# Nyquist-row products moved to GpSimd, one-time bf16 casts moved to ScalarE, and inverse transforms and residual adds rescheduled one group later

A Trainium2 kernel in raw Bass, reviewed for correctness before it was run.

## The reference

~~~python
import numpy as np
import jax
import jax.numpy as jnp
def _softmax(x, axis=-1):
    return jax.nn.softmax(x, axis=axis)
def _gelu(x):
    return jax.nn.gelu(x, approximate=True)
def _silu(x):
    return jax.nn.silu(x)
def _sigmoid(x):
    return jax.nn.sigmoid(x)
def _layernorm(x, axis=-1, eps=1e-05):
    m = jnp.mean(x, axis=axis, keepdims=True)
    v = jnp.var(x, axis=axis, keepdims=True)
    return (x - m) / jnp.sqrt(v + eps)
def _scatter_add(tgt, idx, src, axis=0):
    return tgt.at[idx].add(src)
def _segment_sum(src, seg, n):
    return jax.ops.segment_sum(src, seg, n)
kernel_name = 'mk_xattn_ffn_d1_seqx_r8_371e19'
def setup_inputs(seed: int=0):
    np.random.seed(seed)
    _w = jnp.asarray
    def _rec_inputs():
        import jax
        import jax.numpy as jnp
        _rk = jax.random.key(seed)
        x = 7.22e-05 + 1 * jax.random.normal(jax.random.fold_in(_rk, 1), (32, 64, 128), jnp.float32)
        _lenS = 64 - jax.random.randint(jax.random.fold_in(_rk, 7), (32,), 0, max(1, 64 // 4) + 1, jnp.int32)
        _lenS2 = 64 - jax.random.randint(jax.random.fold_in(_rk, 8), (32,), 0, max(1, 64 // 4) + 1, jnp.int32)
        _ctx_1024P = jax.random.normal(jax.random.fold_in(_rk, 11), (32, 16, 128), jnp.float32)
        _ctx_1024c = jax.random.dirichlet(jax.random.fold_in(_rk, 511), 0.3 * jnp.ones((16,), jnp.float32), (32, 64))
        _ctx_1024t = jnp.einsum('bsk,bkd->bsd', _ctx_1024c, _ctx_1024P)
        _ctx_1024t = _ctx_1024t * jax.lax.rsqrt(jnp.mean(jnp.square(_ctx_1024t)) + 1e-12) * 0.953939
        ctx_1024 = 4.13588e-05 + 0.999923 * (_ctx_1024t + 0.3 * jax.random.normal(jax.random.fold_in(_rk, 611), (32, 64, 128), jnp.float32))
        return (x, ctx_1024)
    x, ctx_1024 = _rec_inputs()
    def _L0_xattn_setup():
        import jax, jax.numpy as jnp
        import numpy as np
        R = 3.9
        STRENGTH = 0.1
        N_ITER = 10
        I0 = 1.0
        OMEGA = 1.0
        KWAVE = 2.0
        ALPHA_BASE = 1.0
        LC = 0.5
        DE = 2.0
        CHIRP_N = 1
        AMIN = 0.1
        AMAX = 3.0
        FD = 1.5
        T = 0.0
        ATT_ALPHA = 1.5
        EPS = 1e-10
        FCI = 0.7
        STAB = 0.8
        DEMAND = 0.6
        BASE = 0.5
        SENS = 1.0
        DECAY = 0.1
        B, S, D4 = (4, 256, 128)
        def hamilton(a, b):
            aw, ax, ay, az = jnp.split(a, 4, axis=-1)
            bw, bx, by, bz = jnp.split(b, 4, axis=-1)
            w = aw * bw - ax * bx - ay * by - az * bz
            x = aw * bx + ax * bw + ay * bz - az * by
            y = aw * by - ax * bz + ay * bw + az * bx
            z = aw * bz + ax * by - ay * bx + az * bw
            return jnp.concatenate([w, x, y, z], axis=-1)
        key = jax.random.key(seed)
        ks = jax.random.split(key, 8)
        sc = 0.02
        return {'query': jax.random.normal(ks[0], (B, S, D4), jnp.float32), 'memory': jax.random.normal(ks[1], (B, S, D4), jnp.float32), 'Wq': jax.random.normal(ks[2], (D4, D4), jnp.float32) * sc, 'bq': jnp.zeros((D4,), jnp.float32), 'Wk': jax.random.normal(ks[3], (D4, D4), jnp.float32) * sc, 'bk': jnp.zeros((D4,), jnp.float32), 'Wv': jax.random.normal(ks[4], (D4, D4), jnp.float32) * sc, 'bv': jnp.zeros((D4,), jnp.float32)}
    _L0_xattn_all = _L0_xattn_setup()
    _L0_xattn_in = {k: v for k, v in _L0_xattn_all.items() if k in ('Wq', 'bq', 'Wk', 'bk', 'Wv', 'bv')}
    del _L0_xattn_all
    def _L0_ffn_setup():
        import jax, jax.numpy as jnp
        import numpy as np
        D_MODEL = 128
        NUM_EXPERTS = 8
        TOP_K = 2
        B, S = (1, 256)
        key = jax.random.key(seed)
        ks = jax.random.split(key, 8)
        sd = 1.0 / np.sqrt(D_MODEL)
        x = jax.random.normal(ks[0], (B, S, D_MODEL), dtype=jnp.float32)
        gate_w = jax.random.normal(ks[1], (D_MODEL, NUM_EXPERTS), dtype=jnp.float32) * sd
        gate_b = jnp.zeros((NUM_EXPERTS,), dtype=jnp.float32)
        w1 = jax.random.normal(ks[2], (NUM_EXPERTS, D_MODEL, 8 * D_MODEL), dtype=jnp.float32) * sd
        b1 = jnp.zeros((NUM_EXPERTS, 8 * D_MODEL), dtype=jnp.float32)
        w2 = jax.random.normal(ks[3], (NUM_EXPERTS, 4 * D_MODEL, D_MODEL), dtype=jnp.float32) * (1.0 / np.sqrt(4 * D_MODEL))
        b2 = jnp.zeros((NUM_EXPERTS, D_MODEL), dtype=jnp.float32)
        return {'x': x, 'gate_w': gate_w, 'gate_b': gate_b, 'w1': w1, 'b1': b1, 'w2': w2, 'b2': b2}
    _L0_ffn_all = _L0_ffn_setup()
    _L0_ffn_in = {k: v for k, v in _L0_ffn_all.items() if k in ('gate_w', 'gate_b', 'w1', 'b1', 'w2', 'b2')}
    del _L0_ffn_all
    return {'x': x, 'ctx_1024': ctx_1024, 'L0_xattn_Wq': _L0_xattn_in['Wq'], 'L0_xattn_bq': _L0_xattn_in['bq'], 'L0_xattn_Wk': _L0_xattn_in['Wk'], 'L0_xattn_bk': _L0_xattn_in['bk'], 'L0_xattn_Wv': _L0_xattn_in['Wv'], 'L0_xattn_bv': _L0_xattn_in['bv'], 'L0_ffn_gate_w': _L0_ffn_in['gate_w'], 'L0_ffn_gate_b': _L0_ffn_in['gate_b'], 'L0_ffn_w1': _L0_ffn_in['w1'], 'L0_ffn_b1': _L0_ffn_in['b1'], 'L0_ffn_w2': _L0_ffn_in['w2'], 'L0_ffn_b2': _L0_ffn_in['b2']}
def reference(x, ctx_1024, L0_xattn_Wq, L0_xattn_bq, L0_xattn_Wk, L0_xattn_bk, L0_xattn_Wv, L0_xattn_bv, L0_ffn_gate_w, L0_ffn_gate_b, L0_ffn_w1, L0_ffn_b1, L0_ffn_w2, L0_ffn_b2):
    import jax
    import jax.numpy as jnp
    def _L0_xattn_ref(query, memory, Wq, bq, Wk, bk, Wv, bv):
        import jax, jax.numpy as jnp
        import numpy as np
        R = 3.9
        STRENGTH = 0.1
        N_ITER = 10
        I0 = 1.0
        OMEGA = 1.0
        KWAVE = 2.0
        ALPHA_BASE = 1.0
        LC = 0.5
        DE = 2.0
        CHIRP_N = 1
        AMIN = 0.1
        AMAX = 3.0
        FD = 1.5
        T = 0.0
        ATT_ALPHA = 1.5
        EPS = 1e-10
        FCI = 0.7
        STAB = 0.8
        DEMAND = 0.6
        BASE = 0.5
        SENS = 1.0
        DECAY = 0.1
        B, S, D4 = (4, 256, 128)
        def hamilton(a, b):
            aw, ax, ay, az = jnp.split(a, 4, axis=-1)
            bw, bx, by, bz = jnp.split(b, 4, axis=-1)
            w = aw * bw - ax * bx - ay * by - az * bz
            x = aw * bx + ax * bw + ay * bz - az * by
            y = aw * by - ax * bz + ay * bw + az * bx
            z = aw * bz + ax * by - ay * bx + az * bw
            return jnp.concatenate([w, x, y, z], axis=-1)
        s = jax.nn.sigmoid(jnp.linalg.norm(query, axis=-1))
        for _ in range(N_ITER):
            s = R * s * (1.0 - s)
        q = query * (1.0 + STRENGTH * (s[..., None] - 0.5))
        seq = q.shape[1]
        alpha = float(np.clip(ALPHA_BASE * (1.0 + LC * (FD - DE) / DE), AMIN, AMAX))
        beta = 2 * CHIRP_N + 1 - 2 * FD
        lam = jnp.arange(seq, dtype=q.dtype) / seq
        wave = I0 * jnp.sin(OMEGA * T + alpha * lam) * jnp.cos(OMEGA * T - KWAVE * lam + beta * lam ** 2)
        q = q * (1.0 + 0.1 * wave[None, :, None])
        dop = (1 - DECAY) * BASE + DECAY * jax.nn.sigmoid(jnp.float32(FCI * SENS))
        ser = (1 - DECAY) * BASE + DECAY * jax.nn.sigmoid(jnp.float32(STAB * SENS))
        nor = (1 - DECAY) * BASE + DECAY * jax.nn.sigmoid(jnp.float32(DEMAND * SENS))
        mem = memory * (0.4 * dop + 0.3 * ser + 0.3 * nor)
        Q = q @ Wq.T + bq
        K = mem @ Wk.T + bk
        V = mem @ Wv.T + bv
        Qf = jnp.fft.fft(Q, axis=-2)
        Kf = jnp.fft.fft(K, axis=-2)
        Vf = jnp.fft.fft(V, axis=-2)
        kidx = jnp.arange(seq, dtype=jnp.float32)
        filt = jnp.exp(1j * ATT_ALPHA * jnp.arctan(jnp.log(kidx + EPS)))[None, :, None]
        QK = hamilton(Qf * filt, Kf * filt)
        QKV = hamilton(QK, Vf * filt)
        attended = jnp.fft.ifft(QKV, axis=-2).real.astype(query.dtype)
        return attended
    def _L0_ffn_ref(x, gate_w, gate_b, w1, b1, w2, b2):
        import jax, jax.numpy as jnp
        import numpy as np
        D_MODEL = 128
        NUM_EXPERTS = 8
        TOP_K = 2
        B, S = (1, 256)
        gate_logits = jnp.einsum('bsd,de->bse', x, gate_w) + gate_b
        weights, indices = jax.lax.top_k(gate_logits, TOP_K)
        weights = jax.nn.softmax(weights, axis=-1)
        h = jnp.einsum('bsd,edh->ebsh', x, w1) + b1[:, None, None, :]
        xh, gh = jnp.split(h, 2, axis=-1)
        act = jax.nn.silu(gh) * xh
        out_e = jnp.einsum('ebsf,efd->ebsd', act, w2) + b2[:, None, None, :]
        out_e = jnp.transpose(out_e, (1, 2, 0, 3))
        sel = jnp.take_along_axis(out_e, indices[..., None], axis=2)
        return jnp.sum(sel * weights[..., None], axis=2)
    x = x + _L0_xattn_ref(_layernorm(x, axis=-1), ctx_1024, L0_xattn_Wq, L0_xattn_bq, L0_xattn_Wk, L0_xattn_bk, L0_xattn_Wv, L0_xattn_bv)
    x = x + _L0_ffn_ref(_layernorm(x, axis=-1), L0_ffn_gate_w, L0_ffn_gate_b, L0_ffn_w1, L0_ffn_b1, L0_ffn_w2, L0_ffn_b2)
    return x
_drawn_inputs = setup_inputs
def setup_inputs(seed=0):
    import zlib
    import numpy as np
    out = dict(_drawn_inputs(seed))
    spreads = {'L0_xattn_bq': (0.0, 0.1),
     'L0_xattn_bk': (0.0, 0.1),
     'L0_xattn_bv': (0.0, 0.1),
     'L0_ffn_gate_b': (0.0, 0.8),
     'L0_ffn_b1': (0.0, 0.8),
     'L0_ffn_b2': (0.0, 2.0)}
    factors = {'L0_ffn_gate_w': 3.343, 'L0_ffn_w1': 2.751, 'L0_ffn_w2': 2.906}
    for name, (base, spread) in spreads.items():
        noise = np.random.default_rng([zlib.crc32(name.encode()), seed]).standard_normal(out[name].shape)
        drawn = base * np.exp(spread * noise) if base else spread * noise
        out[name] = jnp.asarray(drawn.astype(out[name].dtype))
    for name, factor in factors.items():
        out[name] = (out[name] * factor).astype(out[name].dtype)
    return out
~~~

## The kernel before

This version passed the check below.

Parts that the change does not touch are left out, as marked.

~~~python
from contextlib import ExitStack
import numpy as np
import concourse.bass as bass
from concourse import mybir
F32 = mybir.dt.float32
F32R = mybir.dt.float32r
BF16 = mybir.dt.bfloat16
I32 = mybir.dt.int32
ALU = mybir.AluOpType
ACT = mybir.ActivationFunctionType
AX = mybir.AxisListType.X
P = 128
BATCH, SEQ, D = 32, 64, 128
TOK = BATCH * SEQ
NT = TOK // P
G = NT // 2
SLOTS = SEQ // 2
E = 8
FF = 512
FC = FF // P
CH = 2
XT = 256
MAX_TILES = (CH * TOK - E) // XT + E
HALVES = XT // P
AHEAD = 3
NCOL = HALVES * (MAX_TILES + AHEAD)
HOT_STARTS = (0, NT // 4, NT // 2, NT - NT // 4, NT - NT // 8)
HOT_PARTS = tuple(zip(HOT_STARTS, HOT_STARTS[1:] + (NT,)))
QUAD = D // 4
TURNS = (range(0, 4), range(4, 8), range(8, 12), range(12, 14), range(14, NT))
NEG = -3.0e38
LN_EPS = 1e-5
BACK = ((0, 3), (3, 8), (8, 13), (13, NT))
LOGISTIC_R, LOGISTIC_N = 3.9, 10
NYQ_SCALE = float(np.exp(3j * 1.5 * np.arctan(np.log(SLOTS + 1e-10))).real) / SEQ
BF16_ONE = 0x3F80
_W = [("ident", 128), ("fwd", 2 * 128), ("alt", 2 * 2), ("wave", 1), ("dc", 3 * 128),
# ... lines 38 to 43 left out
NCONST = _at
NFIRST = COL["inv"][0]
FROM_RE = {(0, 0, 0): (0, 1), (0, 0, 1): (2, 1), (1, 0, 0): (2, -1), (1, 0, 1): (0, 1),
           (0, 1, 0): (1, 1), (0, 1, 1): (3, 1), (1, 1, 0): (3, 1), (1, 1, 1): (1, -1)}
FROM_IM = {(0, 0, 0): (1, -1), (0, 0, 1): (3, -1), (1, 0, 0): (3, -1), (1, 0, 1): (1, 1),
           (0, 1, 0): (0, 1), (0, 1, 1): (2, 1), (1, 1, 0): (2, -1), (1, 1, 1): (0, 1)}
def constants():
# ... lines 51 to 82 left out
    put("wave", np.tile(1.0 + 0.1 * wave, 2))
# ... lines 84 to 86 left out
    put("iota", np.tile(np.arange(P), (P, 1)))
    put("pcol", np.arange(P)[:, None] + P * np.arange(CH)[None, :])
    put("rev", np.tile(E - np.arange(E), (P, 1)))
    put("steps", np.tile(XT * np.arange(E), (P, 1)))
# ... lines 91 to 104 left out
class Steps:
    def __init__(self, eng, sem):
        self.eng, self.sem, self.n, self.base = eng, sem, 0, 0
    def done(self, ins):
        ins.then_inc(self.sem, 1)
        self.n += 1
    def settle(self):
        self.eng.wait_ge(self.sem, self.base + self.n)
    def enter(self, at, per_body):
        self.start, self.per_body = self.n, per_body
# ... lines 115 to 118 left out
def build(nc, x, ctx_in, wq, bq, wk, bk, wv, bv, gate_w, gate_b, w1, b1, w2, b2, cst, nyq, out, mem_scale):
    xn_dram = nc.dram_tensor("xn_rows", [TOK, D], F32, kind="Internal").ap()
    y_rows = CH * TOK + P * NCOL
    y_dram = nc.dram_tensor("y_rows", [y_rows, D], F32, kind="Internal").ap()
    tiles = lambda ap: ap.rearrange("(t p) d -> p t d", p=P)
    x_t, ctx_t, out_t, xn_t = tiles(x), tiles(ctx_in), tiles(out), tiles(xn_dram)
    with ExitStack() as ctx:
        def sb(name, shape, dt=F32):
            return ctx.enter_context(nc.sbuf_tensor(name, shape, dt))
        def sem(name):
            return ctx.enter_context(nc.semaphore(name))
# ... lines 130 to 155 left out
        b2_sb = sb("b2_sb", [P, E, D])
        b1_col = sb("b1_col", [P, E * 2 * FC])
        stats = sb("stats", [P, NT, 6])
        tok = sb("tok", [P, 16, NT])
        spec = sb("spec", [P, 2, 2, 2, P])
        spec_n = sb("spec_n", [P, 2, BATCH])
        q_basis = sb("q_basis", [P, 2, 256])
        prod1 = sb("prod1", [P, 4, 256])
        half1 = sb("half1", [P, 4, 128])
        prod2 = sb("prod2", [P, 4, 256])
        half2 = sb("half2", [P, 4, 128])
        mat = sb("mat", [P, 2, 2, 64])
        mat2 = sb("mat2", [P, 2, 2, 64])
        sums = sb("sums", [P, 2, 14 * QUAD])
        q_n = sb("q_n", [BATCH, 128])
        prod_n = sb("prod_n", [BATCH, 2, 256])
        half_n = sb("half_n", [BATCH, 2, 128])
        mat_n = sb("mat_n", [BATCH, 2, 64])
        sums_n = sb("sums_n", [BATCH, 2, 64])
        nyq_parts = sb("nyq_parts", [P, 2, 64], BF16)
        nyq_mid = sb("nyq_mid", [BATCH, 2, 64], BF16)
        nyq_rest = sb("nyq_rest", [BATCH, 2, 64])
        logit = sb("logit", [P, NT, E])
        logit2 = sb("logit2", [P, NT, E])
        rt = sums[:].rearrange("p a b -> p (a b)")[:, 0:6 * NT * E].rearrange("p (n t e) -> p n t e", n=6, e=E)
        hot = sb("hot", [P, CH, NT, E])
        chosen = sb("chosen", [P, E, NT])
        ranks = sb("ranks", [P, E, NT])
        slot_e = sb("slot_e", [P, E, NT])
        ex = sb("ex", [P, 10, E])
        ex2 = sb("ex2", [P, E, E])
        rowsum = sb("rowsum", [P, E], BF16)
        tri_b = sb("tri_b", [P, P], BF16)
        ones_b = sb("ones_b", [P, P], BF16)
        bounds = sb("bounds", [P, E], I32)
        slot = sb("slot", [P, CH * NT])
# ... lines 192 to 211 left out
        bank = ctx.enter_context(nc.psum_tensor("bank", [P, 8, 512], F32))
        def C(name, rows=P):
            return const[0:rows, COL[name][0]:COL[name][1]]
        def mat_steps(half, m2):
            h = half[:].rearrange("p (i q) (r c d) -> p i q r c d", i=2, r=2, d=QUAD)
            m = m2[:].rearrange("p i r (c d) -> p i (r c) d", d=QUAD)
            return ((m[:, 0, 0:2], h[:, 0, 0, 0], h[:, 0, 1, 1], ALU.subtract),
                    (m[:, 0, 2:4], h[:, 0, 0, 1, ::-1], h[:, 0, 1, 0, ::-1], ALU.add),
                    (m[:, 1, 2:4], h[:, 1, 0, 1], h[:, 1, 1, 0], ALU.add),
                    (m[:, 1, 0], h[:, 1, 0, 0, 1], h[:, 1, 1, 1, 1], ALU.subtract),
                    (m[:, 1, 1], h[:, 1, 1, 1, 0], h[:, 1, 0, 0, 0], ALU.subtract))
        def sum_steps(m2, s):
            n0, n1 = (m2[:, i].rearrange("p r (c d) -> p (r c) d", d=QUAD) for i in range(2))
            at = s.rearrange("p (n d) -> p n d", d=QUAD)
            pairs = lambda n: n.rearrange("p (r c) d -> p r c d", r=2)
            add = s[:, 0:6 * QUAD].rearrange("p (r c d) -> p r c d", r=2, d=QUAD)[:, :, 0:3:2]
            return ((add, pairs(n0), pairs(n1), ALU.add),
                    (at[:, 6:9:2], n1[:, 0:2], n0[:, 0:2], ALU.subtract),
                    (at[:, 1:8:6][:, ::-1], n0[:, 2:4], n1[:, 2:4], ALU.subtract))
        const_in, rest_in, ctx_in_s, w_in, small_in = (sem(n) for n in ("const_in", "rest_in", "ctx_in", "w_in", "small_in"))
        x_in = [sem(f"x_in{c}") for c in range(2)]
        bias_in, b1_in, w1_hi_ready, w1_ready = (sem(n) for n in ("bias_in", "b1_in", "w1_hi_ready", "w1_ready"))
        w1_in = [sem(f"w1_in{i}") for i in range(4)]
        ident_ready, bias_split, warm_ready, w1_first_hi = (sem(n) for n in ("ident_ready", "bias_split", "warm_ready", "w1_first_hi"))
        w2_in, nyq_in, padded, nyq_split = sem("w2_in"), sem("nyq_in"), sem("padded"), sem("nyq_split")
        w_turned, basis_ready, parts_ready, bias_ready, b1_turned, b1_ready = (
            sem(n) for n in ("w_turned", "basis_ready", "parts_ready", "bias_ready", "b1_turned", "b1_ready"))
        v_step, p_step, a_step = sem("v_step"), sem("p_step"), sem("a_step")
        var_ready, sd_ready, norm_ready, exp_ready, scale_ready = (
            sem(n) for n in ("var_ready", "sd_ready", "norm_ready", "exp_ready", "scale_ready"))
        q_ready, nyq_dft, nyq_spec, nyq_proj, nyq_q, nyq_sums = (
            sem(n) for n in ("q_ready", "nyq_dft", "nyq_spec", "nyq_proj", "nyq_q", "nyq_sums"))
        q_basis_ready, last_sums = sem("q_basis_ready"), sem("last_sums")
        dft_done, spec_ready, qk_done, v_done, prod1_ready, half1_ready, prod2_ready, half2_ready, sums_ready, att_done, x1_ready = (
            sem(n) for n in ("dft_done", "spec_ready", "qk_done", "v_done", "prod1_ready", "half1_ready", "prod2_ready",
                             "half2_ready", "sums_ready", "att_done", "x1_ready"))
        var2_ready, sd2_ready, scale2_ready, xn_ready, xn_out, x1_turned, x1T_ready, gate_done = (
            sem(n) for n in ("var2_ready", "sd2_ready", "scale2_ready", "xn_ready", "xn_out", "x1_turned",
                             "x1T_ready", "gate_done"))
        gap_ready, gap_exp, rowsum_ready, counted, bounds_ready, hot_hi_ready, hot_p_ready, hot_c_ready, hots_ready, listed, rows_ready = (
            sem(n) for n in ("gap_ready", "gap_exp", "rowsum_ready", "counted", "bounds_ready", "hot_hi_ready", "hot_p_ready", "hot_c_ready", "hots_ready",
                             "listed", "rows_ready"))
        gathered = [[sem(f"gathered{par}{h}") for h in range(HALVES)] for par in range(2)]
        scattered = [[sem(f"scattered{par}{h}") for h in range(HALVES)] for par in range(2)]
        x_moved, xT_turned, xT_hi_ready, xT_ready, up_done, silu_ready, act_ready, down_done, y_ready = (
            sem(n) for n in ("x_moved", "xT_turned", "xT_hi_ready", "xT_ready", "up_done", "silu_ready", "act_ready", "down_done", "y_ready"))
        lists_taken = sem("lists_taken")
        y_in_s = [sem(f"y_in{c}") for c in range(4)]
# ... lines 260 to 262 left out
        def _(sp):
# ... lines 264 to 267 left out
            sp.dma_start(w1_pair[0], w1[0:2].rearrange("e d h -> d e h")).then_inc(w1_in[0], 16)
            sp.dma_start(const[:, NFIRST:], cst[:, NFIRST:]).then_inc(rest_in, 16)
            sp.dma_start(nyq_inv, nyq).then_inc(nyq_in, 16)
            def load_w1(i):
                sp.dma_start(w1_pair[i], w1[2 * i:2 * i + 2].rearrange("e d h -> d e h")).then_inc(w1_in[i], 16)
            load_w1(1)
            sp.dma_start(b2_sb[:].rearrange("p e d -> p (e d)"),
                         b2.rearrange("e d -> (e d)").partition_broadcast(P)).then_inc(small_in, 16)
            sp.dma_start(w2_sb[:], w2.rearrange("e (c f) d -> f (e c) d", f=P)).then_inc(w2_in, 16)
            sp.wait_ge(x1_ready, G)
            load_w1(2)
# ... lines 279 to 297 left out
        def _(a):
# ... lines 299 to 301 left out
            for i, b in enumerate((bq, bk, bv)):
                a.dma_start(bias_col[:, i:i + 1], b.unsqueeze(1)).then_inc(bias_in, 16)
            a.dma_start(b1_rows[:], b1.rearrange("e (c f) -> (e c) f", f=P)).then_inc(b1_in, 16)
            a.dma_start(gw_sb[:], gate_w).then_inc(small_in, 16)
# ... lines 306 to 314 left out
            def to_basis(m, table):
                for (r, ri, c), (part, sign) in table.items():
                    at = r * 128 + ri * 64 + c * QUAD
                    nc.scalar.activation(basis[:, :, m, at:at + QUAD], turned[:, :, part * QUAD:(part + 1) * QUAD],
                                         ACT.Copy, scale=float(sign)).then_inc(basis_ready, 1)
            to_basis(0, FROM_RE)
            to_basis(1, FROM_IM)
            def high_part(e):
                if e % 2 == 0:
                    a.wait_ge(w1_in[e // 2], 16)
                nc.scalar.activation(w1_hi[:, e, :], w1_pair[e // 2][:, e % 2, :], ACT.Copy).then_inc(w1_hi_ready, 1)
            a.wait_ge(scale_ready, 1)
            def normalise(tiles):
# ... lines 328 to 330 left out
            def keep_spectra(g, par):
                a.wait_ge(dft_done, g + 1)
                nc.scalar.activation(spec[:, par].rearrange("p s r n -> p (s r n)"), bank[:, par, :],
                                     ACT.Copy).then_inc(spec_ready, 1)
            def keep_q(g, par):
                a.wait_ge(qk_done, g + 1)
                nc.scalar.activation(q_basis[:, par, :], bank[:, 2 + par, 0:256], ACT.Copy).then_inc(q_basis_ready, 1)
            normalise(range(0, 4))
            keep_spectra(0, 0)
            normalise(range(4, 8))
            keep_q(0, 0)
            keep_spectra(1, 1)
            normalise(range(8, 12))
            keep_q(1, 1)
            normalise(range(12, NT))
            keep_spectra(2, 0)
            a.wait_ge(nyq_dft, 1)
            nc.scalar.activation(spec_n[:], bank[:, 7, 0:2 * BATCH], ACT.Copy).then_inc(nyq_spec, 1)
            a.wait_ge(nyq_proj, 1)
            nc.scalar.activation(q_n[:], bank[0:BATCH, 6, 0:128], ACT.Copy).then_inc(nyq_q, 1)
            for e in range(2, 4):
                high_part(e)
            for g in range(2, G - 2):
                keep_q(g, g % 2)
                keep_spectra(g + 1, 1 - g % 2)
            keep_q(G - 2, 0)
            keep_spectra(G - 1, 1)
            keep_q(G - 1, 1)
            nc.scalar.activation(taken_a[:], C("pcol", 1)[:, 0:1], ACT.Sqrt)
            def keep_x1T(n, tiles):
                a.wait_ge(x1_turned, n)
                k = len(tiles)
                nc.scalar.activation(x1T[:, tiles[0]:tiles[0] + k, :].rearrange("p t n -> p (t n)"),
                                     bank[:, x1T_bank(tiles[0]), 0:k * P], ACT.Copy).then_inc(x1T_ready, 1)
            for n, tiles in enumerate(TURNS):
                keep_x1T(n + 1, tiles)
            a.wait_ge(var2_ready, 1)
            nc.scalar.activation(tok[:, 3, :], tok[:, 2, :], ACT.Sqrt).then_inc(sd2_ready, 1)
            a.wait_ge(scale2_ready, 1)
            for t in range(NT):
                nc.scalar.activation(q_sb[:, t, :], x1_sb[:, t, :], ACT.Identity,
# ... lines 372 to 374 left out
            for j in range(CH):
                n = slice(j * NT, (j + 1) * NT)
                a.wait_ge(hot_hi_ready, j + 1)
                nc.scalar.activation(hot_val[:, n, 0, :], hot_hi[:, n], ACT.Copy, scale=C("pcol")[:, j:j + 1]).then_inc(hot_p_ready, 1)
            for t in range(NT):
                nc.scalar.activation(by_choice(hot_val)[:, :, t, 1, :], hot_hi.rearrange("p (j t) c -> p j t c", j=CH)[:, :, t, :],
                                     ACT.Copy, scale=float(t + 1)).then_inc(hot_c_ready, 1)
            for e in range(4, E):
                high_part(e)
            nc.scalar.activation(taken_a[:], C("pcol", 1)[:, 0:1], ACT.Silu)
            def keep_xT_hi(n):
                a.wait_ge(xT_turned, n + 1)
                nc.scalar.activation(xT_hi[:], bank[:, 4, 0:XT], ACT.Copy).then_inc(xT_hi_ready, 1)
            a.wait_ge(bounds_ready, 1)
            ends = [a.value_load(bounds[0:1, e:e + 1], min_val=e + 1, max_val=MAX_TILES) for e in range(E)]
# ... lines 390 to 405 left out
        def _(v):
# ... lines 407 to 432 left out
            for pad in (bbasis[:], nyq_parts[:].rearrange("p q n -> p (q n)")):
                nc.vector.memset(pad, 0.0).then_inc(padded, 1)
            v.wait_ge(padded, 2)
            for c in range(2):
                v.wait_ge(x_in[c], 16)
# ... lines 438 to 441 left out
            v.wait_ge(const_in, 16)
            cp(ident_b[:], C("ident")).then_inc(ident_ready, 1)
            cp(dc9[:].rearrange("p i n -> p (i n)"), C("dc")).then_inc(bias_ready, 1)
            v.wait_ge(var_ready, 1)
            v.wait_ge(sd_ready, 2)
# ... lines 447 to 458 left out
            st.settle()
            stt(tok[:, 10, :], tok[:, 9, :], -1.0, tok[:, 0, :], ALU.mult, ALU.mult).then_inc(scale_ready, 1)
            v.wait_ge(parts_ready, 1)
            parts = bank[0:9, 5, 128:256]
# ... lines 463 to 466 left out
            def low_part(e):
                if e < 2:
                    v.wait_ge(w1_first_hi, e + 1)
                else:
                    v.wait_ge(w1_hi_ready, e - 1)
                tt(w1_lo[:, e, :], w1_pair[e // 2][:, e % 2, :], w1_hi[:, e, :].bitcast(F32), ALU.subtract).then_inc(w1_ready, 1)
            v.wait_ge(w1_in[0], 16)
            for e in range(2):
                cp(w1_hi[:, e, :], w1_pair[0][:, e, :]).then_inc(w1_first_hi, 1)
            for e in range(2):
                low_part(e)
            v.wait_ge(b1_turned, 1)
            cp(b1_col[:], bank[:, 3, 0:E * 2 * FC]).then_inc(b1_ready, 1)
            def multiply(left, right, prod, rows=P):
                n = prod.shape[1]
                for j in range(2):
# ... lines 483 to 487 left out
                return last
            def combine(half, dst):
                h = half[:].rearrange("p (i q) n -> p i q n", i=2)
                st.done(tt(dst[:, :, 0, :], h[:, :, 0, 0:64], h[:, :, 1, 64:128], ALU.subtract))
# ... lines 492 to 501 left out
            def add_halves(prod, half):
                st.done(tt(half[:], prod[:, :, 0:128], prod[:, :, 128:256], ALU.add))
            def stage(g, par, residuals, beside=None):
                qk = bank[:, 2 + par, :].rearrange("p (s n) -> p s n", s=2)
                left = q_basis[:, par, :].rearrange("p (n d) -> p n d", n=4)
                v.wait_ge(q_basis_ready, g + 1)
                multiply(left, qk[:, 1, :], prod1).then_inc(prod1_ready, 1)
                for r, p in residuals:
                    residual(r, p)
                v.wait_ge(prod1_ready, g + 1)
                add_halves(prod1, half1)
                for r, p in residuals:
                    residual_stats(r)
                if beside:
                    beside()
                st.settle()
                combine(half1, mat)
                st.settle()
                if g:
                    v.wait_ge(half2_ready, g)
                v.wait_ge(v_done, g + 1)
                multiply(mat[:].rearrange("p i q d -> p (i q) d"), bank[:, 4 + par, 0:256], prod2).then_inc(prod2_ready, 1)
            stage(0, 0, [])
            stage(1, 1, [])
            def combine_n(dst):
                st.done(tt(half_n[:], prod_n[:, :, 0:128], prod_n[:, :, 128:256], ALU.add))
                st.settle()
                tt(dst[:, 0, :], half_n[:, 0, 0:64], half_n[:, 1, 64:128], ALU.subtract).then_inc(nyq_sums, 1)
                tt(dst[:, 1, :], half_n[:, 0, 64:128], half_n[:, 1, 0:64], ALU.add).then_inc(nyq_sums, 1)
            v.wait_ge(nyq_q, 1)
            st.done(multiply(q_n[:].rearrange("p (n d) -> p n d", n=2), bank[0:BATCH, 6, 256:512], prod_n, BATCH))
            st.settle()
            combine_n(mat_n)
            def nyquist_v():
                v.wait_ge(nyq_sums, 2)
                st.done(multiply(mat_n, bank[0:BATCH, 7, 128:384], prod_n, BATCH))
            stage(2, 0, [], beside=nyquist_v)
            st.settle()
            combine_n(sums_n)
            v.wait_ge(nyq_sums, 4)
            st.done(ts(nyq_parts[0:BATCH], sums_n[:], NYQ_SCALE, None, ALU.mult))
            op(stt, nyq_rest[:], sums_n[:], NYQ_SCALE, nyq_parts[0:BATCH], ALU.mult, ALU.subtract)
            op(cp, nyq_mid[:], nyq_rest[:])
            st.settle()
            cp(nyq_parts[BATCH:2 * BATCH], nyq_mid[:]).then_inc(nyq_split, 1)
            tt(nyq_parts[2 * BATCH:3 * BATCH], nyq_rest[:], nyq_mid[:], ALU.subtract).then_inc(nyq_split, 1)
            stage(3, 1, [(0, 0), (1, 1)])
            v.wait_ge(rest_in, 16)
            st.done(cp(tri_b[:], C("tri")))
            st.done(cp(ones_b[:], C("ones")))
            st.done(cp(iota_b[:], C("iota")))
            for g in range(4, G):
                stage(g, g % 2, [(g - 2, g % 2)])
            v.wait_ge(prod2_ready, G)
            add_halves(prod2, half1)
            st.settle()
            for step in mat_steps(half1, mat):
                st.done(tt(*step))
            st.settle()
            for step in sum_steps(mat, sums[:, 1, 0:9 * QUAD]):
                tt(*step).then_inc(last_sums, 1)
            residual(G - 2, 0)
            residual_stats(G - 2)
            residual(G - 1, 1)
            residual_stats(G - 1)
            st.settle()
            ln_moments(every).then_inc(var2_ready, 1)
            by_tile_e = lambda ap: ap.rearrange("p (t e) -> p t e", e=E)
            over_e = lambda ap: ap.unsqueeze(2).to_broadcast([P, NT, E])
            over_t = lambda ap: ap.unsqueeze(1).to_broadcast([P, NT, E])
            rev = over_t(C("rev"))
            v.wait_ge(gate_done, NT + 1)
            op(tt, logit2[:], over_e(tok[:, 0, :]), over_t(bank[:, 4, NT * E:(NT + 1) * E]), ALU.mult)
            op(tt, logit2[:], by_tile_e(bank[:, 4, 0:NT * E]), logit2[:], ALU.subtract)
            v.wait_ge(var2_ready, 1)
            v.wait_ge(sd2_ready, 1)
            ln_rstd(every)
            st.settle()
            stt(tok[:, 10, :], tok[:, 4, :], -1.0, tok[:, 0, :], ALU.mult, ALU.mult).then_inc(scale2_ready, 1)
            op(tt, logit2[:], logit2[:], over_e(tok[:, 4, :]), ALU.mult)
            v.wait_ge(small_in, 48)
# ... lines 583 to 594 left out
            st.done(tt(chosen[:], by_e(hot[:, 0]), by_e(hot[:, 1]), ALU.add))
            tt(tok[:, 12, :], tok[:, 15, :], tok[:, 11, :], ALU.subtract).then_inc(gap_ready, 1)
            op(nc.vector.tensor_tensor_scan, ranks[:].rearrange("p e t -> p (e t)"), C("reset"),
               chosen[:].rearrange("p e t -> p (e t)"), 0.0, ALU.mult, ALU.add)
            st.settle()
            cp(rowsum[:], ranks[:, :, NT - 1]).then_inc(rowsum_ready, 1)
            v.wait_ge(counted, 1)
            op(cp, ex[:, 0, :], bank[:, 3, E:2 * E])
            op(tt, ex2[:], ex[:, 0, :].unsqueeze(2).to_broadcast([P, E, E]),
               C("steps").unsqueeze(1).to_broadcast([P, E, E]), ALU.is_gt)
            op(nc.vector.tensor_reduce, ex[:, 1, :], ex2[:], AX, ALU.add)
            op(ts, ex[:, 1, :], ex[:, 1, :], 1.0, None, ALU.max)
            op(nc.vector.tensor_tensor_scan, ex[:, 2, :], C("ones")[:, 0:E], ex[:, 1, :], 0.0, ALU.mult, ALU.add)
            op(tt, ex[:, 3, :], ex[:, 2, :], ex[:, 1, :], ALU.subtract)
            cp(bounds[:], ex[:, 2, :]).then_inc(bounds_ready, 1)
            op(stt, ex[:, 4, :], ex[:, 3, :], float(XT), bank[:, 3, 0:E], ALU.mult, ALU.add)
            op(tt, slot_e[:], ranks[:], chosen[:], ALU.subtract)
            op(tt, slot_e[:], slot_e[:], ex[:, 4, :].unsqueeze(2).to_broadcast([P, E, NT]), ALU.add)
            st.settle()
            for j in range(CH):
                st.done(tt(rt[:, 2 + j], hot[:, j], slot_e[:].rearrange("p e t -> p t e"), ALU.mult))
            st.settle()
            for j in range(CH):
                st.done(nc.vector.tensor_reduce(slot[:, j * NT:(j + 1) * NT], rt[:, 2 + j], AX, ALU.add))
            op(cp, slot_i[:, 0, :], slot[:])
            st.settle()
            st.done(ts(slot_i[:, 1, :], slot_i[:, 0, :], 7, None, ALU.logical_shift_right))
            st.done(ts(slot_i[:, 2, :], slot_i[:, 0, :], P - 1, None, ALU.bitwise_and))
            op(cp, slot_f[:], slot_i[:, 1:3, :])
            st.settle()
            for j in range(CH):
                n = slice(j * NT, (j + 1) * NT)
                shape_hi = [P, NT, NCOL]
                tt(hot_hi[:, n], iota_b[:, 0:NCOL].unsqueeze(1).to_broadcast(shape_hi),
                   slot_f[:, 0, n].unsqueeze(2).to_broadcast(shape_hi), ALU.is_equal).then_inc(hot_hi_ready, 1)
            slot_lo = slot_f[:, 1, :].rearrange("p (j t) -> p j t", j=CH)
            for first, end in HOT_PARTS:
                shape_lo = [P, CH, end - first, P]
                tt(hot_lo.rearrange("p (j t) q -> p j t q", j=CH)[:, :, first:end],
                   iota_b[:].unsqueeze(1).unsqueeze(1).to_broadcast(shape_lo),
                   slot_lo[:, :, first:end].unsqueeze(3).to_broadcast(shape_lo), ALU.is_equal).then_inc(hots_ready, 1)
            by_tile = lambda ap: ap.rearrange("p (t h) -> p t h", h=HALVES)
            v.wait_ge(listed, 1)
            op(cp, row[:, 5, :], bank[:, 7, 0:NCOL])
            st.settle()
            st.done(stt(row[:, 0, :], bank[:, 7, NCOL:2 * NCOL], float(P), row[:, 5, :], ALU.mult, ALU.add))
            st.done(ts(row[:, 3, :], row[:, 5, :], float(P), float(-P), ALU.is_ge, ALU.mult))
            op(stt, row[:, 4, :], row[:, 0, :], float(-P), row[:, 3, :], ALU.add, ALU.add)
            st.done(stt(row[:, 1, :], bank[:, 7, NCOL:2 * NCOL], 0.0, C("dummy"), ALU.is_equal, ALU.mult))
            st.settle()
            ts(lists_all[:, 0:MAX_TILES + AHEAD, 0, :], by_tile(row[:, 4, :]), 0.0, None, ALU.max).then_inc(rows_ready, 1)
            op(ts, row[:, 5, :], row[:, 5, :], float(NT), -1.0, ALU.mult, ALU.add)
            op(tt, row[:, 5, :], row[:, 5, :], bank[:, 7, NCOL:2 * NCOL], ALU.add)
            op(stt, row[:, 2, :], row[:, 3, :], (CH * NT - 1.0 / P) / CH, row[:, 5, :], ALU.mult, ALU.add)
            st.settle()
            stt(lists_all[:, AHEAD:, 1, :], by_tile(row[:, 2, :]), float(CH), by_tile(row[:, 1, :]), ALU.mult, ALU.add).then_inc(rows_ready, 1)
            def keep_xT(n):
                v.wait_ge(xT_hi_ready, n + 1)
                tt(xT_lo[:], bank[:, 4, 0:XT], xT_hi[:].bitcast(F32), ALU.subtract).then_inc(xT_ready, 1)
            def move_x(n):
                cp(x_now[:], xg[:, bass.ds(n % 2, 1)].rearrange("p o h d -> p (o h) d")).then_inc(x_moved, 1)
            def end_of(e):
                return v.value_load(bounds[0:1, e:e + 1], min_val=e + 1, max_val=MAX_TILES)
# ... lines 658 to 670 left out
            for e in range(E):
                with v.Fori(ends[e - 1] if e else 0, ends[e]) as t:
# ... lines 673 to 682 left out
                    tt(y_sb[:, bass.ds(t % 2, 1)].rearrange("p o h d -> p (o h) d"), bank[:, 5:7, 0:D],
                       b2_sb[:, e:e + 1, :].to_broadcast([P, HALVES, D]), ALU.add).then_inc(y_ready, 1)
                    for h in range(HALVES):
                        v.wait_ge(gathered[0][h], (t // 2) * 16 + 32)
# ... lines 687 to 706 left out
        def _(p):
# ... lines 708 to 715 left out
            chain(copy, bias_part[:, 0:3], bias_col[:])
            chain(tt, bias_rest[:], bias_col[:], bias_part[:, 0:3], ALU.subtract)
            chain(copy, bias_part[:, 3:6], bias_rest[:])
            st.settle()
            tt(bias_part[:, 6:9], bias_rest[:], bias_part[:, 3:6], ALU.subtract).then_inc(bias_split, 1)
            def finish(g, par):
                p.wait_ge(prod2_ready, g + 1)
                tt(half2[:], prod2[:, :, 0:128], prod2[:, :, 128:256], ALU.add).then_inc(half2_ready, 1)
                p.wait_ge(half2_ready, g + 1)
                for step in mat_steps(half2, mat2):
                    st.done(tt(*step))
                st.settle()
                if g >= 2:
                    p.wait_ge(att_done, g - 1)
                add, sub_re, sub_im = sum_steps(mat2, sums[:, par, 0:9 * QUAD])
                st.done(tt(*add))
                st.done(tt(*sub_re))
                st.settle()
                tt(*sub_im).then_inc(sums_ready, 1)
                p.wait_ge(sums_ready, g + 1)
            for g in range(G - 1):
                finish(g, g % 2)
            for n, (par, h) in enumerate((par, h) for par, h in ((0, 0), (0, 1), (1, 0), (1, 1), (1, 0), (1, 1))):
                at = CH * TOK + P * HALVES * MAX_TILES + 32 * n
                p.dma_start(y_dram[at:at + 32], const[0:32, 0:D]).then_inc(scattered[par][h], 16)
            p.wait_ge(bounds_ready, 1)
            last = p.value_load(bounds[0:1, E - 1:E], min_val=E, max_val=MAX_TILES)
            p.wait_ge(rows_ready, 1)
            def take_waits(cell):
                tt(taken[:, cell:cell + 1], C("pcol", 1)[:, 0:1], C("pcol", 1)[:, 0:1], ALU.add)
            def gather(par, offsets):
                for h in range(HALVES):
                    nc.gpsimd.indirect_dma_start(
                        out=xg[:, par, h, :], out_offset=None, in_=xn_dram,
                        in_offset=bass.IndirectOffsetOnAxis(ap=offsets[:, h:h + 1], axis=0)).then_inc(gathered[par][h], 16)
            def take_lists(t, par, pair):
# ... lines 752 to 757 left out
            def scatter(t, par):
                p.wait_ge(y_ready, t + 2)
                take_waits(1)
                for h in range(HALVES):
                    nc.gpsimd.indirect_dma_start(
                        out=y_dram, out_offset=bass.IndirectOffsetOnAxis(ap=lists_now[:, par, 1, h:h + 1], axis=0),
                        in_=y_sb[:, par, h, :], in_offset=None).then_inc(scattered[par][h], 16)
            p.wait_ge(xn_out, 64)
            gather(0, lists_all[:, 0, 0])
# ... lines 767 to 781 left out
        def _(pe):
# ... lines 783 to 825 left out
            def project(g):
# ... lines 827 to 839 left out
                last.then_inc(v_done, 1)
            def inverse(g):
                if g < G - 1:
                    pe.wait_ge(sums_ready, g + 1)
# ... lines 844 to 849 left out
                for j in range(2):
                    at = bank[:, 6 + g % 2, 128 * j:128 * j + 128]
                    mm(at, inv[:, j, 0], sums[:, g % 2, 0:4 * QUAD], start=True, stop=False, skip_group_check=True)
                    mm(at, inv[:, j, 1], sums[:, g % 2, 5 * QUAD:9 * QUAD], start=False, stop=False, skip_group_check=True)
                    pe.wait_ge(nyq_split, 2)
                    last = mm(at.rearrange("p (q d) -> p q d", q=4), signs[:, (2 * g + j) * P:(2 * g + j + 1) * P],
                              nyq_parts[:].rearrange("p q (c d) -> p c q d", d=QUAD), start=False, stop=True, skip_group_check=True)
# ... lines 857 to 864 left out
            def gate_sum():
                pe.wait_ge(prod2_ready, G - 1)
                pe.wait_ge(small_in, 48)
                mm(bank[:, 4, NT * E:(NT + 1) * E], C("ones"), gw_sb[:], start=True, stop=True).then_inc(gate_done, 1)
            def gate(groups):
                for tiles in groups:
# ... lines 871 to 884 left out
            dft(2)
            nyquist(0, q_sb, range(12, NT)).then_inc(nyq_dft, 1)
            pe.wait_ge(nyq_spec, 1)
            for i in range(3):
                dst = bank[0:BATCH, 6, 256 * i:256 * i + 256] if i < 2 else bank[0:BATCH, 7, 128:384]
                n = 256 if i else 128
                last = mm(dst[:, 0:n], spec_n[:, min(i, 1), :], basis[:, i, 0, 0:n], start=True, stop=True)
            last.then_inc(nyq_proj, 1)
            pe.wait_ge(rest_in, 16)
            pe.wait_ge(nyq_in, 16)
            for g in range(1, G):
                if g + 1 < G:
                    project(g + 1)
                if g + 2 < G:
                    dft(g + 2)
                if g == 2:
                    pe.wait_ge(nyq_sums, 2)
                    inverse(0)
                if g == G - 1:
                    pe.wait_ge(prod1_ready, G - 1)
                    keep_warm(2)
                    turn_x1(TURNS[0:3])
                    gate_sum()
                    gate(TURNS[0:2])
                if g >= 2:
                    inverse(g - 1)
            gate(TURNS[2:3])
            inverse(G - 1)
            pe.wait_ge(prod1_ready, G)
            turn_x1(TURNS[3:4])
            turn_x1(TURNS[4:5])
            gate(TURNS[3:5])
            pe.wait_ge(rowsum_ready, 1)
            mm(bank[:, 3, 0:E], tri_b[:], rowsum[:], start=True, stop=True)
            mm(bank[:, 3, E:2 * E], ones_b[:], rowsum[:], start=True, stop=True).then_inc(counted, 1)
            pe.wait_ge(bounds_ready, 1)
            ends = [pe.value_load(bounds[0:1, e:e + 1], min_val=e + 1, max_val=MAX_TILES) for e in range(E)]
            pe.wait_ge(hot_p_ready, CH)
            for t in range(NT):
                if t in HOT_STARTS:
                    pe.wait_ge(hots_ready, HOT_STARTS.index(t) + 1)
                pe.wait_ge(hot_c_ready, t + 1)
                for j in range(CH):
                    n = j * NT + t
                    last = mm(bank[:, 7, 0:2 * NCOL], hot_lo[:, n, :], hot_val[:, n].rearrange("p a c -> p (a c)"),
                              start=(n == 0), stop=(n == CH * NT - 1))
            last.then_inc(listed, 1)
            def turn_x():
                for h in range(HALVES):
# ... lines 934 to 941 left out
            heat(2)
            pe.wait_ge(w2_in, 16)
            for e in range(E):
                pe.wait_ge(w1_ready, e + 1)
# ... lines 946 to 967 left out
_INS = ["x", "ctx_1024", "L0_xattn_Wq", "L0_xattn_bq", "L0_xattn_Wk", "L0_xattn_bk", "L0_xattn_Wv", "L0_xattn_bv",
        "L0_ffn_gate_w", "L0_ffn_gate_b", "L0_ffn_w1", "L0_ffn_b1", "L0_ffn_w2", "L0_ffn_b2"]
def kernel(**inputs):
# ... lines 971 to 974 left out
    for name in _INS:
# ... lines 976 to 979 left out
        args.append(nc.dram_tensor(f"in_{name}", arr.shape, mybir.dt.from_np(arr.dtype), kind="ExternalInput").ap())
    cst, nyq, mem_scale = constants()
    for name, arr in (("const_table", cst), ("const_nyquist", nyq)):
        arrays[name] = arr
        args.append(nc.dram_tensor(name, arr.shape, F32, kind="ExternalInput").ap())
    out = nc.dram_tensor("out_0", (TOK, D), F32, kind="ExternalOutput").ap()
# ... lines 986 to 989 left out
~~~

## The change

The change takes load off VectorE in the attention pipeline. ScalarE copies the Nyquist K and V projections out of PSUM into a new `kv_n` tile, so GpSimd can form both Nyquist Hamilton products between `finish(1, 1)` and `finish(2, 0)`. VectorE keeps only the split into bf16 parts, placed beside stage 3, and ScalarE makes `tri_b`, `ones_b` and `iota_b`. TensorE issues inverses 0 to 5 one group later so that it does not stall on the Nyquist row, and the residual adds move to stages 4 to 7 to match.

~~~diff
--- before.py
+++ after.py
@@ -167,8 +167,9 @@
         mat = sb("mat", [P, 2, 2, 64])
         mat2 = sb("mat2", [P, 2, 2, 64])
         sums = sb("sums", [P, 2, 14 * QUAD])
         q_n = sb("q_n", [BATCH, 128])
+        kv_n = sb("kv_n", [BATCH, 2, 256])
         prod_n = sb("prod_n", [BATCH, 2, 256])
         half_n = sb("half_n", [BATCH, 2, 128])
         mat_n = sb("mat_n", [BATCH, 2, 64])
         sums_n = sb("sums_n", [BATCH, 2, 64])
@@ -232,9 +233,9 @@
         x_in = [sem(f"x_in{c}") for c in range(2)]
         bias_in, b1_in, w1_hi_ready, w1_ready = (sem(n) for n in ("bias_in", "b1_in", "w1_hi_ready", "w1_ready"))
         w1_in = [sem(f"w1_in{i}") for i in range(4)]
         ident_ready, bias_split, warm_ready, w1_first_hi = (sem(n) for n in ("ident_ready", "bias_split", "warm_ready", "w1_first_hi"))
-        w2_in, nyq_in, padded, nyq_split = sem("w2_in"), sem("nyq_in"), sem("padded"), sem("nyq_split")
+        w2_in, nyq_in, padded, nyq_split, casts_ready = (sem(n) for n in ("w2_in", "nyq_in", "padded", "nyq_split", "casts_ready"))
         w_turned, basis_ready, parts_ready, bias_ready, b1_turned, b1_ready = (
             sem(n) for n in ("w_turned", "basis_ready", "parts_ready", "bias_ready", "b1_turned", "b1_ready"))
         v_step, p_step, a_step = sem("v_step"), sem("p_step"), sem("a_step")
         var_ready, sd_ready, norm_ready, exp_ready, scale_ready = (
@@ -347,13 +348,19 @@
             a.wait_ge(nyq_dft, 1)
             nc.scalar.activation(spec_n[:], bank[:, 7, 0:2 * BATCH], ACT.Copy).then_inc(nyq_spec, 1)
             a.wait_ge(nyq_proj, 1)
             nc.scalar.activation(q_n[:], bank[0:BATCH, 6, 0:128], ACT.Copy).then_inc(nyq_q, 1)
+            nc.scalar.activation(kv_n[:, 0], bank[0:BATCH, 6, 256:512], ACT.Copy).then_inc(nyq_q, 1)
+            nc.scalar.activation(kv_n[:, 1], bank[0:BATCH, 7, 128:384], ACT.Copy).then_inc(nyq_q, 1)
             for e in range(2, 4):
                 high_part(e)
             for g in range(2, G - 2):
                 keep_q(g, g % 2)
                 keep_spectra(g + 1, 1 - g % 2)
+                if g == 3:
+                    a.wait_ge(rest_in, 16)
+                    for dst, name in ((tri_b, "tri"), (ones_b, "ones"), (iota_b, "iota")):
+                        nc.scalar.activation(dst[:], C(name), ACT.Copy).then_inc(casts_ready, 1)
             keep_q(G - 2, 0)
             keep_spectra(G - 1, 1)
             keep_q(G - 1, 1)
             nc.scalar.activation(taken_a[:], C("pcol", 1)[:, 0:1], ACT.Sqrt)
@@ -522,37 +529,20 @@
                 v.wait_ge(v_done, g + 1)
                 multiply(mat[:].rearrange("p i q d -> p (i q) d"), bank[:, 4 + par, 0:256], prod2).then_inc(prod2_ready, 1)
             stage(0, 0, [])
             stage(1, 1, [])
-            def combine_n(dst):
-                st.done(tt(half_n[:], prod_n[:, :, 0:128], prod_n[:, :, 128:256], ALU.add))
+            stage(2, 0, [])
+            def split_nyquist():
+                v.wait_ge(nyq_sums, 4)
+                st.done(ts(nyq_parts[0:BATCH], sums_n[:], NYQ_SCALE, None, ALU.mult))
+                op(stt, nyq_rest[:], sums_n[:], NYQ_SCALE, nyq_parts[0:BATCH], ALU.mult, ALU.subtract)
+                op(cp, nyq_mid[:], nyq_rest[:])
                 st.settle()
-                tt(dst[:, 0, :], half_n[:, 0, 0:64], half_n[:, 1, 64:128], ALU.subtract).then_inc(nyq_sums, 1)
-                tt(dst[:, 1, :], half_n[:, 0, 64:128], half_n[:, 1, 0:64], ALU.add).then_inc(nyq_sums, 1)
-            v.wait_ge(nyq_q, 1)
-            st.done(multiply(q_n[:].rearrange("p (n d) -> p n d", n=2), bank[0:BATCH, 6, 256:512], prod_n, BATCH))
-            st.settle()
-            combine_n(mat_n)
-            def nyquist_v():
-                v.wait_ge(nyq_sums, 2)
-                st.done(multiply(mat_n, bank[0:BATCH, 7, 128:384], prod_n, BATCH))
-            stage(2, 0, [], beside=nyquist_v)
-            st.settle()
-            combine_n(sums_n)
-            v.wait_ge(nyq_sums, 4)
-            st.done(ts(nyq_parts[0:BATCH], sums_n[:], NYQ_SCALE, None, ALU.mult))
-            op(stt, nyq_rest[:], sums_n[:], NYQ_SCALE, nyq_parts[0:BATCH], ALU.mult, ALU.subtract)
-            op(cp, nyq_mid[:], nyq_rest[:])
-            st.settle()
-            cp(nyq_parts[BATCH:2 * BATCH], nyq_mid[:]).then_inc(nyq_split, 1)
-            tt(nyq_parts[2 * BATCH:3 * BATCH], nyq_rest[:], nyq_mid[:], ALU.subtract).then_inc(nyq_split, 1)
-            stage(3, 1, [(0, 0), (1, 1)])
-            v.wait_ge(rest_in, 16)
-            st.done(cp(tri_b[:], C("tri")))
-            st.done(cp(ones_b[:], C("ones")))
-            st.done(cp(iota_b[:], C("iota")))
-            for g in range(4, G):
-                stage(g, g % 2, [(g - 2, g % 2)])
+                cp(nyq_parts[BATCH:2 * BATCH], nyq_mid[:]).then_inc(nyq_split, 1)
+                tt(nyq_parts[2 * BATCH:3 * BATCH], nyq_rest[:], nyq_mid[:], ALU.subtract).then_inc(nyq_split, 1)
+            stage(3, 1, [], beside=split_nyquist)
+            for g, late in zip(range(4, G), ((0, 1), (2,), (3,), (4, 5))):
+                stage(g, g % 2, [(r, r % 2) for r in late])
             v.wait_ge(prod2_ready, G)
             add_halves(prod2, half1)
             st.settle()
             for step in mat_steps(half1, mat):
@@ -621,8 +611,9 @@
             st.done(ts(slot_i[:, 1, :], slot_i[:, 0, :], 7, None, ALU.logical_shift_right))
             st.done(ts(slot_i[:, 2, :], slot_i[:, 0, :], P - 1, None, ALU.bitwise_and))
             op(cp, slot_f[:], slot_i[:, 1:3, :])
             st.settle()
+            v.wait_ge(casts_ready, 3)
             for j in range(CH):
                 n = slice(j * NT, (j + 1) * NT)
                 shape_hi = [P, NT, NCOL]
                 tt(hot_hi[:, n], iota_b[:, 0:NCOL].unsqueeze(1).to_broadcast(shape_hi),
@@ -732,9 +723,29 @@
                 st.done(tt(*sub_re))
                 st.settle()
                 tt(*sub_im).then_inc(sums_ready, 1)
                 p.wait_ge(sums_ready, g + 1)
-            for g in range(G - 1):
+            def product_n(left, right):
+                for j in range(2):
+                    l = left[:, :, j * QUAD:(j + 1) * QUAD].unsqueeze(2).to_broadcast([BATCH, 2, 4, QUAD])
+                    r = right[:, 128 * j:128 * j + 128].rearrange("p (m c) -> p m c", c=QUAD).unsqueeze(
+                        1).to_broadcast([BATCH, 2, 4, QUAD])
+                    st.done(tt(prod_n[:, :, 128 * j:128 * j + 128].rearrange("p n (m c) -> p n m c", c=QUAD), l, r, ALU.mult))
+                st.settle()
+                st.done(tt(half_n[:], prod_n[:, :, 0:128], prod_n[:, :, 128:256], ALU.add))
+                st.settle()
+            def combine_n(dst):
+                tt(dst[:, 0, :], half_n[:, 0, 0:64], half_n[:, 1, 64:128], ALU.subtract).then_inc(nyq_sums, 1)
+                tt(dst[:, 1, :], half_n[:, 0, 64:128], half_n[:, 1, 0:64], ALU.add).then_inc(nyq_sums, 1)
+            finish(0, 0)
+            finish(1, 1)
+            p.wait_ge(nyq_q, 3)
+            product_n(q_n[:].rearrange("p (n d) -> p n d", n=2), kv_n[:, 0])
+            combine_n(mat_n)
+            p.wait_ge(nyq_sums, 2)
+            product_n(mat_n, kv_n[:, 1])
+            combine_n(sums_n)
+            for g in range(2, G - 1):
                 finish(g, g % 2)
             for n, (par, h) in enumerate((par, h) for par, h in ((0, 0), (0, 1), (1, 0), (1, 1), (1, 0), (1, 1))):
                 at = CH * TOK + P * HALVES * MAX_TILES + 32 * n
                 p.dma_start(y_dram[at:at + 32], const[0:32, 0:D]).then_inc(scattered[par][h], 16)
@@ -896,26 +907,28 @@
                 if g + 1 < G:
                     project(g + 1)
                 if g + 2 < G:
                     dft(g + 2)
-                if g == 2:
-                    pe.wait_ge(nyq_sums, 2)
+                if g == 3:
+                    pe.wait_ge(nyq_q, 3)
                     inverse(0)
+                if g >= 3:
+                    inverse(g - 2)
                 if g == G - 1:
                     pe.wait_ge(prod1_ready, G - 1)
                     keep_warm(2)
                     turn_x1(TURNS[0:3])
                     gate_sum()
                     gate(TURNS[0:2])
-                if g >= 2:
-                    inverse(g - 1)
+                    inverse(G - 2)
             gate(TURNS[2:3])
             inverse(G - 1)
             pe.wait_ge(prod1_ready, G)
             turn_x1(TURNS[3:4])
             turn_x1(TURNS[4:5])
             gate(TURNS[3:5])
             pe.wait_ge(rowsum_ready, 1)
+            pe.wait_ge(casts_ready, 3)
             mm(bank[:, 3, 0:E], tri_b[:], rowsum[:], start=True, stop=True)
             mm(bank[:, 3, E:2 * E], ones_b[:], rowsum[:], start=True, stop=True).then_inc(counted, 1)
             pe.wait_ge(bounds_ready, 1)
             ends = [pe.value_load(bounds[0:1, e:e + 1], min_val=e + 1, max_val=MAX_TILES) for e in range(E)]
~~~

## The check

The check is the build for the chip, then a run in the instruction-level simulator with its race detector on. The run must end, and the outputs must be finite and agree with the reference within bounds. The ways it can end:

A. it passes
B. a data race: two accesses to the same memory (SBUF, PSUM or DRAM) that nothing orders, a PSUM bank conflict among them
C. a semaphore race: a wait that different increments can meet, or an increment or clear that is not ordered with a wait and can change what the wait sees
D. deadlock or hang: instructions wait on each other for ever, whether the build finds the cycle, the simulator stops, or the run times out
E. NaN or inf turns up in an output or on the way
F. wrong values: finite, but they differ from the reference by more than the check allows
G. a read of memory that was never written or still holds another tile's data, or an access out of bounds
H. the build refuses the kernel: no space, an operand or instruction that the hardware rules do not allow, or a check of the builder such as low-precision accumulation
I. the chip stops the program with an error

## The review, before the run

Sizes: NT = 16, G = 8, QUAD = 32, BATCH = 32.

**Deadlock across the new order (highest risk).** TensorE now runs inverses 0 and 1 at g=3, 2 at g=4, 3 at g=5, 4 at g=6 and 5 then 6 at g=7. Inverse 7 runs after the loop.
- Inverse 0 needs `nyq_q` 3 from ScalarE and `nyq_split` 2 from stage 3. Stage 3 needs `nyq_sums` 4, which GpSimd produces after `finish(1, 1)`. Neither `finish(0, 0)` nor `finish(1, 1)` waits on `att_done`.
- Stage 3 then waits for `half2_ready` 3. `finish(2)` raises it before its own `p.wait_ge(att_done, g - 1)`, so there is no cycle through inverse 0.
- Stage 4 runs residuals 0 and 1 and needs `att_done` 2, issued at g=3. Project 4, ahead of it on TensorE, needs at most stage 2's buffers.
- Inverse 2 needs `sums_ready` 3, from `finish(2)` after `att_done` 1, and residual 0 from stage 4. Stage 4 needs project 4, issued at g=3.
- Inverses 3, 4 and 5 need residuals 1, 2 and 3, in stages 4, 5 and 6. Those stages need only earlier inverses and projections.
- Stage 7 adds residuals 4 and 5 and needs `att_done` 6. Inverse 5 now precedes `turn_x1(TURNS[0:3])`, so turning tiles 8 to 11 can proceed.

**PSUM banks 6 and 7.** GpSimd cannot reach PSUM (the Trainium skill, "PSUM — Partial Sum Buffer"), and the new products read only `q_n`, `mat_n` and `kv_n` in SBUF. ScalarE makes three copies, each raising `nyq_q`. TensorE's `pe.wait_ge(nyq_q, 3)` comes before inverse 0 (bank 6) and inverse 1 (bank 7), so all Nyquist readers are finished.

**Bank reuse between inverse g and residual g-2 (least trusted).** The wait inside `inverse` is in the omitted lines. In the old schedule `sums_ready` already implied residual g-2 for g = 3 to 6; now it does not. For example, `sums_ready` 4 proves stage 3, while residual 1 is in stage 4. Safety therefore needs another wait that implies residual g-2, such as an explicit `x1_ready` wait. The old code already needed one at g=2, since residual 0 was in stage 3 and `sums_ready` 3 proves only stage 2. A general `g >= 2` wait is the likely form.

**GpSimd chain.** Program order does not synchronise the Q7 cores (the skill, "GPSIMD Engine Reference"), but every dependent pair waits. The products settle before `half_n`, and `half_n` settles before `combine_n`. `p.wait_ge(nyq_sums, 2)` covers both `mat_n` and the reuse of `half_n`. VectorE reads `sums_n` after `nyq_sums` 4.

**Shapes.** `left` slices are [32,2,32], broadcast to [32,2,4,32]. `right` slices are [32,128], viewed as [32,4,32] and broadcast to the same shape. Three free dimensions are already used on GpSimd by the `add` step of `sum_steps`. K is bank 6 columns 256:512 and V is bank 7 columns 128:384, matching `kv_n[:, 0]` and `kv_n[:, 1]`.

**Casts.** ScalarE waits for `rest_in`, then raises `casts_ready` three times. TensorE and VectorE both wait for 3 before their uses. The integers in `iota` (0 to 127) are exact in bf16. VectorE lost its own `rest_in` wait, but its uses of `rev`, `steps` and `reset` follow `gate_done`, raised after TensorE waited for `rest_in`.

**`sums` reuse.** VectorE overwrites `sums[:, 1]` after stage 7, whose residual 5 waited for `att_done` 6. Inverse 5 has therefore read it. GpSimd's `finish` keeps its `att_done` waits.

**Counts.** Residuals 0 to 7 each occur once and in order. `range(4, G)` and the tuple of lists both have four entries. The parity `r % 2` matches bank `6 + g % 2`.

**Numerics.** The product is the same fp32 arithmetic on another engine, and the PSUM copies stay fp32.

**Space.** `kv_n` adds 2 KiB per partition. The total is not visible, and views such as `rt` over `sums` suggest that space is watched.

Chances: A 85%, B 5%, C 1%, D 3%, E 0.5%, F 1.5%, G 0.5%, H 3%, I 0.5%.

Forecast: A

## The result

The version passed the check. It also gave the right result on a Trainium2 chip.

## Which parts matter

Each of these was run through the same check:

- the change without its part at lines 356 to 554 (from `keep_q(G - 2, 0)`) of the kernel before: failed with a data race ("PsumBankConflict: PSUM bank conflict (core 0): DVE READ(bank) and the earlier Activation READ(bank) both use PSUM bank 6, partitions 0-31, and nothing orders them: the earlier instruction is Activation instruction #54 and engine DVE is only synchronized with Activation instructions through #53. Two engines may not access one 2048-byte PSUM bank within the same 32-partition quadrant at the same time, reads included and whether or not their bytes overlap (here partitions 0-31 on Activation and 0-31 on DVE): the bank is one single-ported RAM per partition a")
- the change without its part at lines 736 to 903 (from `for g in range(G - 1):`) of the kernel before: deadlocked ("DeadlockException: Deadlock detected! / simulate(): machine quiescent with 27 timeline(s) still parked — deadlock: /   core 0 I-1775: parked on SemWait { wait: SyncWait { sync_type: semaphore, id: 155, ant_name: Some("att_done"), wait_mode: sem_ge_imm, wait_value: Some(1), wait_reg: None }, receive_overhead_ns: 35 }")

## Why

The whole change passed with the race detector on. Two of its parts were also left out in turn, and each time the run failed.

**Who reads banks 6 and 7.** ScalarE now drains the Nyquist projections in three copies, each raising `nyq_q`. The new VectorE code no longer reads these projections from PSUM. GpSimd waits with `p.wait_ge(nyq_q, 3)` and takes the projections from `q_n` and `kv_n` in SBUF. TensorE waits with `pe.wait_ge(nyq_q, 3)` before `inverse(0)` writes bank 6 and `inverse(1)` writes bank 7.

With the part at lines 356 to 554 left out, VectorE keeps its old code: `v.wait_ge(nyq_q, 1)`, then a multiply from `bank[0:BATCH, 6, 256:512]`. The first increment covers only the `q_n` copy, and the new `kv_n[:, 0]` copy of bank 6 follows it. The run reports "DVE READ(bank) and the earlier Activation READ(bank) both use PSUM bank 6, partitions 0-31", with DVE synchronized through #53 and the other reader at #54. That fits these two copies, though the instruction numbers are not counted out here. Read against read was enough.

A TensorE wait of 1 instead of 3 would not by itself order the two `kv_n` copies before the inverse's first matmuls, which stand before `pe.wait_ge(nyq_split, 2)` (not run). `project` reads spectra that ScalarE writes after those copies, so a wait in its left-out lines may order them as well.

**Who raises `nyq_sums`.** Both `combine_n` calls moved from VectorE to GpSimd. With the part at lines 736 to 903 left out, neither engine has one. In code order:
- TensorE, in trip g = 2, stands at `pe.wait_ge(nyq_sums, 2)`, before `inverse(0)`.
- VectorE, in stage 3, waits for `nyq_sums` 4.
- GpSimd, in `finish(2)`, waits for `att_done` 1 after raising `half2_ready`.

The increment GpSimd needs belongs to `inverse(0)`, which TensorE never reaches. The parked wait in the message, `att_done` with value 1, fits `finish(2)`.

**Place of the products on GpSimd.** They stand after `finish(1, 1)` and before `for g in range(2, G - 1):`. Placed after `finish(2)`, they would close a cycle (not run): `finish(2)` waits for inverse 0, inverse 0 for `nyq_split`, stage 3 for `nyq_sums` 4, and those increments would stand after `finish(2)`.

**Place of `inverse(g - 2)` on TensorE.** It stands above the `if g == G - 1:` block. At g = 7 it issues inverse 5, which stage 7's residual 5 needs. `turn_x1(TURNS[0:3])` then reads tiles 8 to 11, the output of residuals 4 and 5. Left below that block, as the old call was, inverse 5 would stand behind a transpose that needs its result (not run).

**GpSimd chain.** `st.settle()` follows the products and the `half_n` add. `p.wait_ge(nyq_sums, 2)` guards `mat_n` and the second use of `half_n`. VectorE takes `sums_n` after `v.wait_ge(nyq_sums, 4)`.

**Casts.** All three follow ScalarE's `a.wait_ge(rest_in, 16)`. The `tri_b` and `ones_b` matmuls and the `hot_hi` compare stand behind waits for `casts_ready` 3.

**Not settled.** Inverse g reuses the bank that residual g−2 reads. The wait for this lies in lines that are left out. The pass shows that the accesses are ordered in this schedule, not by which line. No run isolates the `casts_ready` waits or the TensorE `nyq_q` wait.

## On a chip

A simulator pass leaves open whether every order it saw also holds under the chip's own timing; here the chip run also gave the right result, which covers the timings of that run. The sharpest remaining exposure is a shared PSUM bank: by the Trainium skill, "PSUM — Partial Sum Buffer", the hardware does not arbitrate between two engines on one bank and quadrant, reads included, so a wait must order every such pair.

## The review in hindsight

The forecast was right. Two steps decided it, and the runs bear out both areas.

The first counted three ScalarE copies against `pe.wait_ge(nyq_q, 3)` and noted that GpSimd reads only SBUF. With VectorE left reading bank 6 on a wait of 1, the run failed with a PSUM bank conflict.

The second walked the new order engine by engine: products after `finish(1, 1)`, `half2_ready` raised before the `att_done` wait of `finish(2)`, inverse 5 ahead of `turn_x1(TURNS[0:3])`. With the GpSimd producer and the new TensorE position left out, the run deadlocked on `att_done` 1.

The place it trusted least, bank reuse between inverse g and residual g−2, was reasoned soundly. It showed that `sums_ready` alone no longer orders the two, and that the old schedule already needed another wait at g = 2. That wait lies in left-out lines, so "the likely form" remained an inference; the pass agrees with it. No real flaw shows in the steps that could be checked.

## What to carry to other kernels

When work moves from one engine to another, move the semaphore's producer and every wait on it together: leaving out the new GpSimd producer and the TensorE reordering here ended in a deadlock, and leaving VectorE's old code in place ended in a PSUM bank conflict. When copies are added behind an existing semaphore, recount each wait on it, since a wait for the first increment no longer covers all readers of the bank. Two engines that only read one PSUM bank and quadrant still need an order between them.
